# A change to a kernel

A Trainium2 kernel in raw Bass. Each change is traced through the code before it is run; then its result is given, and at the end why.

## The inputs

From the reference program:

~~~python
kernel_name = 'mk_seq_postln_d2_jaxref_r2_342a64'
~~~

The reference program's inputs, by name, type and shape:

~~~text
L0_attn_x: float32 [8, 1024, 512]
L0_attn_Wq: float32 [512, 128]
L0_attn_bq: float32 [128]
L0_attn_Wk: float32 [512, 128]
L0_attn_bk: float32 [128]
L0_attn_Wv: float32 [512, 128]
L0_attn_bv: float32 [128]
L0_attn_Wa: float32 [512, 1]
L0_attn_ba: float32 [1]
L0_attn_Wb: float32 [512, 1]
L0_attn_bb: float32 [1]
L0_attn_Wg: float32 [512, 128]
L0_attn_bg: float32 [128]
L0_attn_Wo: float32 [128, 512]
L0_attn_bo: float32 [512]
L0_ffn_qweights: int32 [6, 512, 512]
L0_ffn_scales: float32 [6, 512, 32]
L0_ffn_biases: float32 [6, 512]
L0_ffn_lora_a: float32 [6, 32, 512]
L0_ffn_lora_b: float32 [6, 512, 32]
L0_ffn_ln_gamma: float32 [3, 512]
L0_ffn_ln_beta: float32 [3, 512]
L1_attn_Wq: float32 [512, 512]
L1_attn_Wkv: float32 [512, 128]
L1_attn_Wk: float32 [128, 512]
L1_attn_Wv: float32 [128, 0]
L1_attn_Wo: float32 [512, 512]
L1_attn_q_g: float32 [32]
L1_attn_k_g: float32 [32]
L1_ffn_U1: float32 [512, 128]
L1_ffn_V1: float32 [128, 2048]
L1_ffn_b1: float32 [2048]
L1_ffn_U2: float32 [2048, 128]
L1_ffn_V2: float32 [128, 512]
L1_ffn_b2: float32 [512]
~~~

## The kernel

This version passes the check below. Parts that the changes do not touch are left out, as marked.

~~~python
from contextlib import ExitStack
import concourse.bass as bass
from concourse import mybir
F32 = mybir.dt.float32
F32R = mybir.dt.float32r
I32 = mybir.dt.int32
U8 = mybir.dt.uint8
ALU = mybir.AluOpType
ACT = mybir.ActivationFunctionType
P = 128
LN_EPS = 1e-5
LO_ROW = 32
def wait(eng, sem, value):
    if isinstance(value, int) and value <= 0:
        return
    eng.wait_ge(sem, value)
# ... lines 17 to 23 left out
def delta_rule_layer(nc, x, w, consts, masks, x1):
# ... lines 25 to 27 left out
    GB = 4
    GROUPS = batches // GB
    CHUNKS = steps // P
    LEVELS = P.bit_length() - 1
# ... lines 32 to 35 left out
    with nc.cleanup_on_exit(), ExitStack() as ctx:
# ... lines 37 to 45 left out
        minus_half = sb("minus_half", [P, GB])
        eps = sb("eps", [P, GB])
        ident = ident4[:, 0, :]
# ... lines 49 to 61 left out
        khat = per_group("khat", [P, GB, P])
        bv = per_group("bv", [P, GB, P])
        qkT = per_group("qkT", [P, GB, 3, P])
        qkA = per_group("qkA", [P, GB, 2, P])
        DT = per_group("DT", [P, GB, P])
        A = per_group("A", [P, GB, P])
        XZ = per_group("XZ", [P, GB, 2, P])
        S = per_group("S", [P, GB, 2, P])
        xT_hi = sb("xT_hi", [P, GB, KT, P], F32R)
        xT_lo = sb("xT_lo", [P, GB, KT, P], F32R)
        qkv = sb("qkv", [P, GB, 3 * P])
        sq = sb("sq", [P, P])
        ss = sb("ss", [P, GB])
        ss_floor = sb("ss_floor", [P, GB])
        rn = sb("rn", [P, GB])
        rnb = sb("rnb", [P, GB])
        ab = sb("ab", [P, GB, 2])
        kb = sb("kb", [P, GB, P])
# ... lines 80 to 84 left out
        MnT = sb("MnT", [P, GB, P])
        W = [sb(f"W{i}", [P, GB, P]) for i in range(LEVELS)]
# ... lines 87 to 89 left out
        PT = sb("PT", [P, GB, P])
# ... lines 91 to 94 left out
        stats = sb("stats", [P, GB, 6])
# ... lines 96 to 100 left out
        p_tr = [bank("p_tr0"), bank("p_tr1")]
        p_pj = [bank("p_pj0"), bank("p_pj1")]
        p_small = bank("p_small")
        p_wide = bank("p_wide")
        p_pair = [bank("p_pair0"), bank("p_pair1")]
        wide = p_wide[:, :].rearrange("p (s n) -> p s n", s=GB)
        small = p_small[:, :].rearrange("p (s n) -> p s n", s=GB)
        pair = [p[:, :].rearrange("p (s z n) -> p s z n", s=2, z=2) for p in p_pair]
# ... lines 109 to 118 stand in the diff
            Y_ps W_done Z_ps Z_done X_ps X_done inverse_ps inverse_done KS_ps bR_done U_ps UT_ps wU_done UT_done PT_ps PT_done
            S_ps S_done O_ps og_done ogT_ps ogT_hi_done ogT_lo_done attn_ps z_done stats_done mv_done
            veps_done rstd_done x1_done x1_out""".split()
        s_ = {n: sem(n) for n in names}
        x_in_dma = [sem(f"x_in_dma{g}") for g in range(GROUPS)]
        x_res_dma = [sem(f"x_res_dma{g}") for g in range(GROUPS)]
# ... lines 125 to 140 stand in the diff
                    if what in pieces and not recurrence:
                        pieces[what](c, g, i)
                    elif what in pieces and prior is not None:
                        pieces[what](*prior, i)
            preparation(0, 0, None)
            preparation(0, 1, (0, 0))
            with eng.Fori(1, CHUNKS) as c:
                preparation(c, 0, (c - 1, 1))
                preparation(c, 1, (c, 0))
            for what, i, recurrence in ORDER:
                if what in pieces and recurrence:
                    pieces[what](CHUNKS - 1, 1, i)
        @block.sync
        def _(sp):
# ... lines 155 to 157 left out
            sp.dma_start(mask[:, :, :], masks.rearrange("p (l n) -> p l n", l=LEVELS)).then_inc(s_["mask_in"], 16)
# ... lines 159 to 162 left out
            def store(c, g):
                wait(sp, s_["x1_done"], GB * (GROUPS * c + g + 1))
                sp.dma_start(rows(x1, c, g), z[:, :, :]).then_inc(s_["x1_out"], 16)
            with sp.Fori(0, CHUNKS - 1) as c:
                for g in range(GROUPS):
                    wait(sp, s_["xT_ps"], GB * (GROUPS * c + g + 1))
# ... lines 169 to 172 left out
            for g in range(GROUPS):
                store(CHUNKS - 1, g)
            sp.wait_ge(s_["x1_out"], 16 * GROUPS * CHUNKS)
        @block.gpsimd
        def _(pool):
            nc.gpsimd.memset(w_ab[:, :, :].bitcast(F32), 0.0).then_inc(s_["w_ab_zero"], 1)
            nc.gpsimd.memset(minus_half[:, :], -0.5).then_inc(s_["filled"], 1)
# ... lines 180 to 184 left out
            nc.gpsimd.memset(a_first[:, :, :], 0.0).then_inc(s_["filled"], 1)
            for g in range(GROUPS):
                nc.gpsimd.memset(S[g][:, :, :, :], 0.0).then_inc(s_["filled"], 1)
            pool.wait_ge(s_["consts_in"], 16)
# ... lines 189 to 209 stand in the diff
                pool.wait_ge(s_["veps_done"], done)
                nc.gpsimd.tensor_tensor(rstd[:, s:s + 1], veps[:, s:s + 1], minus_half[:, s:s + 1], ALU.pow).then_inc(s_["rstd_done"], 1)
            def residual(s):
                def piece(c, g, _):
                    if s == 0:
                        pool.wait_ge(x_res_dma[g], 16 * c + 16)
# ... lines 216 to 222 stand in the diff
                act.dma_start(w_st[:, :, j * P:(j + 1) * P], w[name].rearrange("(k p) c -> p k c", p=P)).then_inc(s_["w_in"], 16)
            for j, name in enumerate(("Wa", "Wb")):
                act.dma_start(w_st[:, :, PROJ + j:PROJ + j + 1], w[name].rearrange("(k p) c -> p k c", p=P), allow_slow_non_contiguous=True).then_inc(s_["w_in"], 16)
            act.dma_start(wo_st[:, :], w["Wo"]).then_inc(s_["w_in"], 16)
            at = 0
            for name in ("bq", "bk", "bv", "bg"):
                size = w[name].shape[0]
                act.dma_start(b_all[:, at:at + size], w[name].unsqueeze(0).to_broadcast([P, size])).then_inc(s_["b_in"], 16)
                at += size
            act.dma_start(bo_all[:, :], w["bo"].unsqueeze(0).to_broadcast([P, dim])).then_inc(s_["bo_in"], 16)
            for row, name in enumerate(("ba", "bb")):
                act.dma_start(b_ab[row:row + 1, :], w[name].unsqueeze(0)).then_inc(s_["b_in"], 16)
            act.wait_ge(s_["w_in"], 16 * 7)
            nc.scalar.activation(w_hi[:, :, :], w_st[:, :, :], ACT.Copy).then_inc(s_["w_hi_done"], 1)
            nc.scalar.activation(wo_hi[:, :], wo_st[:, :], ACT.Copy).then_inc(s_["w_hi_done"], 1)
            act.wait_ge(s_["b_in"], B_IN)
            act.wait_ge(s_["bank_written"], 2)
            def seed(c, g, s):
                n = GROUPS * c + g
                if s < 2:
                    wait(act, s_["z_done"], GB * (n - 1) - 1 + s)
                else:
                    act.wait_ge(s_["proj_done"], GB * n + s - 1)
                nc.scalar.activation(p_pj[s % 2][:, :], b_all[:, :], ACT.Copy).then_inc(s_["seeded"], 1)
            def xT(c, g, s):
# ... lines 248 to 259 stand in the diff
                act.wait_ge(s_["ab_ps"], GROUPS * c + g + 1)
                nc.scalar.activation(ab_low[:, :, :], p_ab_parts[LO_ROW:, :, :], ACT.Copy).then_inc(s_["ab_low_done"], 1)
                act.wait_ge(s_["ab_sum_done"], GROUPS * c + g + 1)
                nc.scalar.activation(ab_row[:, :, :], ab_sum[:, :, :], ACT.Sigmoid, bias=b_ab[:, :]).then_inc(s_["ab_row_done"], 1)
                nc.scalar.activation(a_rest[:, :, 1:], ab_sum[:, :, 1:], ACT.Sigmoid, bias=b_ab[:, :]).then_inc(s_["ab_row_done"], 1)
            def decay(c, g, _):
                act.wait_ge(s_["abT_ps"], GROUPS * c + g + 1)
                nc.scalar.activation(ab[:, :, :], p_ab, ACT.Copy).then_inc(s_["ab_done"], 1)
# ... lines 268 to 278 stand in the diff
            def Y(c, g, i):
                for h in range(2):
                    act.wait_ge(s_["Z_ps"], 2 * ((LEVELS - 1) * (GROUPS * c + g) + i - 1) + h + 1)
                    nc.scalar.activation(XZ[g][:, 2 * h:2 * h + 2, 1, :], pair[h][:, :, 1, :], ACT.Copy).then_inc(s_["Z_done"], 1)
            def X(c, g, i):
                for h in range(2):
                    act.wait_ge(s_["X_ps"], 2 * ((LEVELS - 2) * (GROUPS * c + g) + i - 1) + h + 1)
                    nc.scalar.activation(XZ[g][:, 2 * h:2 * h + 2, 0, :], pair[h][:, :, 0, :], ACT.Copy).then_inc(s_["X_done"], 1)
            def inverse(c, g, _):
# ... lines 288 to 294 stand in the diff
            nc.vector.tensor_tensor(w_lo[:, :, :], w_st[:, :, 0:PROJ], as_f32(w_hi[:, :, 0:PROJ]), ALU.subtract).then_inc(s_["w_lo_done"], 1)
            dve.wait_ge(s_["w_ab_zero"], 1)
            nc.vector.tensor_copy(w_ab[:, :, 0:2], w_st[:, :, PROJ:]).then_inc(s_["w_ab_done"], 1)
            nc.vector.tensor_tensor(w_ab[:, :, LO_ROW:], w_st[:, :, PROJ:], as_f32(w_hi[:, :, PROJ:]), ALU.subtract).then_inc(s_["w_ab_done"], 1)
# ... lines 299 to 301 left out
            def xT(c, g, s):
                dve.wait_ge(s_["xT_hi_done"], GB * (GROUPS * c + g) + s + 1)
                nc.vector.tensor_tensor(xT_lo[:, s, :, :], tr4[s % 2], as_f32(xT_hi[:, s, :, :]),
                                        ALU.subtract).then_inc(s_["xT_lo_done"], 1)
# ... lines 306 to 336 stand in the diff
                wait_apart(dve, s_["M_ps"], GROUPS * c + g + 1, settled)
                nc.vector.copy_predicated(W[0][:, :, :], mask[:, 0:1, :].to_broadcast([P, GB, P]), wide).then_inc(s_["W0_done"], 1)
            def Y(c, g, i):
                for h in range(2):
                    wait_apart(dve, s_["Y_ps"], 2 * ((LEVELS - 1) * (GROUPS * c + g) + i - 1) + h + 1, settled)
                    nc.vector.copy_predicated(W[i][:, 2 * h:2 * h + 2, :], mask[:, i:i + 1, :].to_broadcast([P, 2, P]),
# ... lines 343 to 349 stand in the diff
                dve.wait_ge(s_["U_ps"], GROUPS * c + g + 1)
                nc.vector.tensor_tensor(wU[:, :, :], pair4[0], DT[g][:, :, P - 1:P].to_broadcast([P, GB, P]), ALU.mult).then_inc(s_["wU_done"], 1)
            def PT_(c, g, _):
                dve.wait_ge(s_["PT_ps"], GROUPS * c + g + 1)
                nc.vector.tensor_tensor(PT[:, :, :], wide, DT[g][:, :, :], ALU.mult).then_inc(s_["PT_done"], 1)
            def O(c, g, _):
                n = GROUPS * c + g
                dve.wait_ge(s_["O_ps"], n + 1)
                nc.vector.tensor_tensor(og[:, :, :], small, gate[g][:, :, :], ALU.mult).then_inc(s_["og_done"], 1)
                for s in range(GB):
                    dve.wait_ge(s_["S_ps"], 2 * n + s // 2 + 1)
                    nc.vector.scalar_tensor_tensor(S[g][:, s, :, :], S[g][:, s, :, :], A[g][:, s, P - 1:P], pair[s // 2][:, s % 2, :, :],
                                                   ALU.mult, ALU.add).then_inc(s_["S_done"], 1)
            def ogT(c, g, _):
                dve.wait_ge(s_["ogT_hi_done"], GROUPS * c + g + 1)
                nc.vector.tensor_tensor(ogT_lo[:, :, :], small, as_f32(ogT_hi[:, :, :]), ALU.subtract).then_inc(s_["ogT_lo_done"], 1)
            def z_(c, g, s):
                n = GROUPS * c + g
                if s == 0:
                    dve.wait_ge(s_["res_done"], GB * n + GB)
# ... lines 370 to 375 stand in the diff
                nc.vector.bn_aggr(mv[:, s, :], stats[:, s, :]).then_inc(s_["mv_done"], 1)
            def norm(c, g, s):
                done = GB * (GROUPS * c + g) + s + 1
                dve.wait_ge(s_["mv_done"], done)
# ... lines 380 to 387 stand in the diff
            pe.wait_ge(s_["filled"], FILLED)
            mm = nc.tensor.matmul
            for i in range(2):
                mm(p_pj[i][:, :], ident, ident4[:, :, :].rearrange("p s n -> p (s n)"), start=True, stop=True).then_inc(s_["bank_written"], 1)
            def xT(c, g, s):
# ... lines 393 to 397 left out
                for k in range(KT):
                    last = nc.tensor.transpose(tr4[s % 2][:, k, :], x_in[g][:, s, k * P:(k + 1) * P], ident)
                last.then_inc(s_["xT_ps"], 1)
            def proj(c, g, s):
                n = GROUPS * c + g
                if isinstance(n, int) and n == s == 0:
                    pe.wait_ge(s_["w_lo_done"], 2)
                pe.wait_ge(s_["xT_lo_done"], GB * n + s + 1)
                pe.wait_ge(s_["seeded"], GB * n + s + 1)
                out, cols = p_pj[s % 2][:, :], slice(0, PROJ)
                for k in range(KT):
                    mm(out, xT_hi[:, s, k, :], w_hi[:, k, cols], start=False, stop=False, skip_group_check=True)
                    mm(out, xT_hi[:, s, k, :], w_lo[:, k, cols], start=False, stop=False, skip_group_check=True)
                    last = mm(out, xT_lo[:, s, k, :], w_hi[:, k, cols], start=False, stop=k == KT - 1, skip_group_check=True)
# ... lines 412 to 418 stand in the diff
                for k in range(KT):
                    mm(p_ab_parts, w_ab[:, k, :], xT_hi[:, :, k, :], start=k == 0, stop=False, skip_group_check=True)
                    last = mm(p_ab_row, w_ab[:, k, 0:2], xT_lo[:, :, k, :], start=False, stop=k == KT - 1, skip_group_check=True)
                last.then_inc(s_["ab_ps"], 1)
            def decay(c, g, _):
                n = GROUPS * c + g
                settled = (s_["filled"], FILLED)
                if not (isinstance(n, int) and n == 0):
                    wait_apart(pe, s_["PT_done"], n, settled)
                wait_apart(pe, s_["ab_row_done"], 2 * n + 2, settled)
                for s in range(GB):
                    last = nc.tensor.transpose(p_ab[:, s, :], ab_row[:, s, :], ident[0:2, 0:2])
# ... lines 431 to 451 stand in the diff
                pe.wait_ge(s_["MnT_done"], n + 1)
                pe.wait_ge(s_["scan_done"], 2 * n + 2)
                for s in range(GB):
                    last = nc.tensor.transpose(wide[:, s, :], MnT[:, s, :], ident)
                last.then_inc(s_["M_ps"], 1)
            def Y(c, g, i):
                n = GROUPS * c + g
                if i == 1:
                    pe.wait_ge(s_["W0_done"], n + 1)
                    wait(pe, s_["S_done"], GB * n)
                for h in range(2):
                    if i > 1:
                        pe.wait_ge(s_["X_done"], 2 * ((LEVELS - 2) * n + i - 2) + h + 1)
                    X = W[0] if i == 1 else XZ[g][:, :, 0, :]
                    for s in (2 * h, 2 * h + 1):
                        last = mm(halves[h][:, s % 2, :], MnT[:, s, :], X[:, s, :], start=True, stop=True)
                    last.then_inc(s_["Y_ps"], 1)
                    for s in (2 * h, 2 * h + 1):
                        last = nc.tensor.transpose(pair[h][:, s % 2, 1, :], X[:, s, :], ident)
                    last.then_inc(s_["Z_ps"], 1)
            def X(c, g, i):
                e = 2 * ((LEVELS - 1) * (GROUPS * c + g) + i - 1)
                for h in range(2):
                    pe.wait_ge(s_["Z_done"], e + h + 1)
                    pe.wait_ge(s_["W_done"], e + h + 1)
                    for s in (2 * h, 2 * h + 1):
                        last = mm(pair[h][:, s % 2, 0, :], XZ[g][:, s, 1, :], W[i][:, s, :], start=True, stop=True)
                    last.then_inc(s_["X_ps"], 1)
            def inverse(c, g, i):
                e = 2 * ((LEVELS - 1) * (GROUPS * c + g) + i - 1)
                for h in range(2):
                    pe.wait_ge(s_["Z_done"], e + h + 1)
                    pe.wait_ge(s_["W_done"], e + h + 1)
                    for s in (2 * h, 2 * h + 1):
                        last = mm(pair[h][:, s % 2, 0, :], W[i][:, s, :], XZ[g][:, s, 1, :], start=True, stop=True)
                    last.then_inc(s_["inverse_ps"], 1)
            def KS(c, g, _):
                n = GROUPS * c + g
                pe.wait_ge(s_["qkA_done"], n + 1)
                wait(pe, s_["S_done"], GB * (n - 1))
                for s in range(GB):
                    last = mm(wide[:, s, :], qkA[g][:, s, 1, :], S[g][:, s, 1, :], start=True, stop=True)
                last.then_inc(s_["KS_ps"], 1)
            def U(c, g, _):
# ... lines 496 to 498 left out
                for s in range(GB):
                    last = mm(pair4[1][:, s, :], bR[:, s, :], XZ[g][:, s, 1, :], start=True, stop=True)
                last.then_inc(s_["UT_ps"], 1)
                for s in range(GB):
                    last = mm(pair4[0][:, s, :], XZ[g][:, s, 1, :], bR[:, s, :], start=True, stop=True)
                last.then_inc(s_["U_ps"], 1)
            def PT_(c, g, _):
                pe.wait_ge(s_["UT_done"], GROUPS * c + g + 1)
                for s in range(GB):
                    last = mm(wide[:, s, :], UT[:, s, :], qkT[g][:, s, 0, :], start=True, stop=True)
# ... lines 509 to 516 stand in the diff
                for s in range(GB):
                    last = mm(small[:, s, :], PT[:, s, :], khat[g][:, s, :], start=False, stop=s == GB - 1, skip_group_check=True)
                last.then_inc(s_["O_ps"], 1)
            def S_(c, g, _):
                n = GROUPS * c + g
                pe.wait_ge(s_["wU_done"], n + 1)
                for s in range(GB):
                    mm(pair[s // 2][:, s % 2, 0, :], wU[:, s, :], khat[g][:, s, :], start=True, stop=True)
                    last = mm(pair[s // 2][:, s % 2, 1, :], khat[g][:, s, :], wU[:, s, :], start=True, stop=True)
                    if s % 2:
                        last.then_inc(s_["S_ps"], 1)
            def ogT(c, g, _):
                pe.wait_ge(s_["og_done"], GROUPS * c + g + 1)
                for s in range(GB):
                    last = nc.tensor.transpose(small[:, s, :], og[:, s, :], ident)
                last.then_inc(s_["ogT_ps"], 1)
            def attn(c, g, s):
                n = GROUPS * c + g
# ... lines 535 to 540 stand in the diff
                mm(out, ogT_lo[:, s, :], wo_hi[:, :], start=False, stop=True).then_inc(s_["attn_ps"], 1)
            run(pe, {"xT": xT, "ab": ab_, "proj": proj, "decay": decay, "qkT": qkT_, "kk": kk, "M": M, "Y": Y, "X": X, "inverse": inverse,
                     "KS": KS, "U": U, "PT": PT_, "S": S_, "O": O, "ogT": ogT, "attn": attn})
def quantised_mlp_layer(nc, x1, w, consts, x3):
    rows_total, dim = x1.shape
    KT = dim // P
    LAYERS, _, RANK = w["lora_b"].shape
    GROUPS = w["scales"].shape[2]
    BLOCKS = LAYERS // 2
    R = 512
    RT = R // P
    STREAMS = 2
# ... lines 553 to 555 left out
    with nc.cleanup_on_exit(), ExitStack() as ctx:
# ... lines 557 to 563 left out
        ident = sb("ident", [P, P])
# ... lines 565 to 576 left out
        with ExitStack() as prep:
# ... lines 578 to 585 left out
            names = """small_in la_in b_in unit_done lbT_ps lbT_done
                dequant_done lbT_now_done lora_ps w_done wT_ps W_hi_done W_lo_done""".split()
# ... lines 588 to 594 left out
            def _(sp):
                sp.dma_start(ident[:, :], consts[:, 0:P]).then_inc(s_["small_in"], 16)
                sp.dma_start(lb[:, :, :, :], w["lora_b"].rearrange("l (k p) r -> p l k r", p=P)).then_inc(s_["small_in"], 16)
                sp.dma_start(scale[:, :, :, :], w["scales"].rearrange("l (k p) g -> p l k g", p=P)).then_inc(s_["small_in"], 16)
                def layer(l):
                    for k in range(KT):
                        wait(sp, s_["dequant_done"], KT * l - KT + k + 1)
# ... lines 602 to 608 left out
            def _(act):
                act.dma_start(la[:, :, :], w["lora_a"].rearrange("l r d -> r l d")).then_inc(s_["la_in"], 16)
                for i, l in enumerate(BIAS_LAYERS):
                    act.dma_start(b_all[:, i, :], w["biases"][l:l + 1, :].to_broadcast([P, dim])).then_inc(s_["b_in"], 16)
# ... lines 613 to 616 left out
                for l in range(LAYERS):
                    act.wait_ge(s_["lbT_ps"], l + 1)
                    nc.scalar.activation(lbT[:, l, :], lora_bank[l % 2][0:RANK, :], ACT.Copy).then_inc(s_["lbT_done"], 1)
                def lora_of(l):
                    wait(act, s_["lora_ps"], KT * l)
                    nc.scalar.activation(lbT_now[:, :].unsqueeze(1), lbT[:, bass.ds(l, 1), :], ACT.Copy).then_inc(s_["lbT_now_done"], 1)
                def high_parts(l):
                    for k in range(KT):
                        act.wait_ge(s_["wT_ps"], KT * l + k + 1)
                        nc.scalar.activation(W_hi[:, bass.ds(l, 1), :, k * P:(k + 1) * P], wT_bank[k][:, :].rearrange("p (l k n) -> p l k n", l=1, k=KT),
                                             ACT.Copy).then_inc(s_["W_hi_done"], 1)
# ... lines 628 to 634 left out
            def _(dve):
                dve.wait_ge(*SMALL_IN)
                nc.vector.tensor_scalar(unit[:, :, :, :], scale[:, :, :, :], 1.0 / QUANT_STEP, None, ALU.mult).then_inc(s_["unit_done"], 1)
                dve.wait_ge(s_["unit_done"], 1)
                def dequant(l, k):
                    dve.wait_ge(q_in[k], 16 * l + 16)
                    wait(dve, s_["wT_ps"], KT * l - KT + k + 1)
                    nc.vector.scalar_tensor_tensor(
                        w_row[:, k, :].rearrange("p (g n) -> p g n", g=GROUPS), q_st[:, k, :].rearrange("p (g n) -> p g n", g=GROUPS), QUANT_STEP,
                        unit[:, bass.ds(l, 1), k, :].rearrange("p l g -> p (l g)").unsqueeze(2).to_broadcast([P, GROUPS, dim // GROUPS]),
                        ALU.subtract, ALU.mult).then_inc(s_["dequant_done"], 1)
# ... lines 646 to 667 left out
            def _(pe):
                pe.wait_ge(*SMALL_IN)
                for l in range(LAYERS):
                    wait(pe, s_["lbT_done"], l - 1)
# ... lines 672 to 676 left out
                def lora(l, k):
# ... lines 678 to 681 left out
                    nc.tensor.matmul(lora_bank[k][:, :].unsqueeze(1), lbT_now[:, k * P:(k + 1) * P], la[:, bass.ds(l, 1), :], start=True, stop=True).then_inc(s_["lora_ps"], 1)
                def transposed(l, k):
                    pe.wait_ge(s_["w_done"], KT * l + k + 1)
                    wait(pe, s_["W_lo_done"], KT * l - KT + k + 1)
# ... lines 686 to 703 left out
        stats = per_stream("stats", [P, RT, 6])
# ... lines 705 to 707 left out
        minus_half = sb("minus_half", [P, RT])
        names = """seeded x_out xT_ps h_part h_hi_done h_lo_done h_biased lin_ps stats_done mv_done var_done
            rstd_done lin_read yT_ps gelu_done g_lo_done mlp_ps h_new z_ps z_done x3_done""".split()
        S = [{n: sem(f"{n}_{m}") for n in names} for m in range(STREAMS)]
# ... lines 712 to 715 left out
        ORDER = []
# ... lines 717 to 748 left out
        def moved(order, piece, after):
            order = [p for p in order if p != piece]
# ... lines 751 to 758 left out
        def run(eng, stages, order):
            for what, m, b, i, behind in order:
                if not behind and what in stages:
                    stages[what](0, m, b, i)
            with eng.Fori(1, STEPS) as t:
                for what, m, b, i, behind in order:
                    if what in stages:
                        stages[what](t - behind, m, b, i)
            for what, m, b, i, behind in order:
                if behind and what in stages:
                    stages[what](STEPS - 1, m, b, i)
        PRODUCTS = [piece for piece in ORDER if piece[0] in ("up", "down", "leave")]
        assert len(PRODUCTS) % len(lin) == 0
        lin_of = {piece[:4]: lin[n % len(lin)] for n, piece in enumerate(PRODUCTS)}
        def lin_free(eng, t, *piece):
            n = [p[:4] for p in PRODUCTS].index(piece) - len(lin)
            what, m, b, i, behind = PRODUCTS[n]
# ... lines 776 to 779 left out
            wait(eng, S[m][signal], count)
        SEED_AHEAD = 2
        ORDER_ACT = []
        for n, piece in enumerate(ORDER):
            if piece in PRODUCTS:
                what, m, b, i, behind = PRODUCTS[(PRODUCTS.index(piece) + SEED_AHEAD) % len(PRODUCTS)]
# ... lines 786 to 795 left out
        def _(sp):
            def load(t, m):
                sp.wait_ge(S[m]["z_ps"], RT * t)
                sp.dma_start(x_in[m][:, :, :], rows(x1, t, m)).then_inc(x_in_dma[m], 16)
            def load_residual(t, m):
                sp.wait_ge(S[m]["yT_ps"], KT * BLOCKS * (t + 1))
                sp.dma_start(y[m][:, :, :], rows(x1, t, m)).then_inc(y_in_dma[m], 16)
            def store(t, m):
                sp.wait_ge(S[m]["x3_done"], RT * t + RT)
                sp.dma_start(rows(x3, t, m), y[m][:, :, :]).then_inc(S[m]["x_out"], 16)
# ... lines 806 to 815 left out
            for m in range(STREAMS):
                sp.wait_ge(S[m]["x_out"], 16 * STEPS)
        @block.gpsimd
        def _(pool):
            nc.gpsimd.memset(minus_half[:, :], -0.5).then_inc(filled, 1)
            def scale_of(t, m, b, r, factor, add):
# ... lines 822 to 825 left out
                nc.gpsimd.tensor_scalar(var[m][:, c], v, factor, add, ALU.mult, ALU.add).then_inc(s["var_done"], 1)
                pool.wait_ge(s["var_done"], n)
                nc.gpsimd.tensor_tensor(rstd[m][:, c], var[m][:, c], minus_half[:, c], ALU.pow).then_inc(s["rstd_done"], 1)
# ... lines 829 to 834 left out
        def _(act):
            def enter(t, m, b, k):
                s = S[m]
                act.wait_ge(s["xT_ps"], KT * t + k + 1)
                nc.scalar.activation(h_hi[m][:, k, :], tr[k][:, :], ACT.Copy).then_inc(s["h_hi_done"], 1)
# ... lines 840 to 845 left out
            def down(t, m, b, k):
# ... lines 847 to 851 left out
                nc.scalar.activation(h_hi[m][:, k, :], h(m, k), ACT.Copy).then_inc(s["h_hi_done"], 1)
            def seed(t, m, b, r):
                lin_free(act, t, "up", m, b, r)
                nc.scalar.activation(lin_of["up", m, b, r][:, :], b_all[:, BIAS_LAYERS.index(2 * b), :], ACT.Copy).then_inc(S[m]["seeded"], 1)
# ... lines 856 to 862 left out
        def _(dve):
            dve.wait_ge(filled, 1)
            def split_h(t, m, at, k, src):
                s = S[m]
                dve.wait_ge(s["h_hi_done"], KT * (BLOCKS * t + at) + k + 1)
                nc.vector.tensor_tensor(h_lo[m][:, k, :], src, as_f32(h_hi[m][:, k, :]), ALU.subtract).then_inc(s["h_lo_done"], 1)
            def enter(t, m, b, k):
                split_h(t, m, 0, k, tr[k][:, :])
            def row_stats(t, m, b, r, src):
                s = S[m]
                n = RT * ((BLOCKS + 1) * t + b) + r
                nc.vector.bn_stats(stats[m][:, r, :], src).then_inc(s["stats_done"], 1)
                wait_apart(dve, s["stats_done"], n + 1, (filled, 1))
                nc.vector.bn_aggr(mv[m][:, r, :], stats[m][:, r, :]).then_inc(s["mv_done"], 1)
            def up(t, m, b, r):
# ... lines 878 to 880 left out
                if b == 0 and r == 0:
                    wait(dve, s["x_out"], 16 * t)
                for e in ([r - 1] if r else []) + ([r] if r == RT - 1 else []):
# ... lines 884 to 886 left out
                    nc.vector.tensor_scalar(y[m][:, e, :], lin_of["up", m, b, e][:, :], mv[m][:, e, 0:1], rstd[m][:, e:e + 1],
                                            ALU.subtract, ALU.mult).then_inc(s["lin_read"], 1)
# ... lines 889 to 906 left out
            def leave(t, m, b, r):
# ... lines 908 to 914 left out
                for e in ([r - 1] if r else []) + ([r] if r == RT - 1 else []):
# ... lines 916 to 918 left out
                    nc.vector.tensor_scalar(y[m][:, e, :], y[m][:, e, :], mv[m][:, e, 0:1], rstd[m][:, e:e + 1],
                                            ALU.subtract, ALU.mult).then_inc(s["x3_done"], 1)
            run(dve, {"enter": enter, "up": up, "turn": turn, "down": down, "leave": leave}, ORDER_DVE)
        @block.tensor
        def _(pe):
            mm = nc.tensor.matmul
            def enter(t, m, b, k):
# ... lines 926 to 928 left out
                if m == 0:
                    wait(pe, S[1]["g_lo_done"], KT * (BLOCKS * t - 1) + k + 1)
                else:
                    pe.wait_ge(S[0]["h_lo_done"], KT * BLOCKS * t + k + 1)
# ... lines 933 to 947 left out
            def turn(t, m, b, k):
# ... lines 949 to 951 left out
                if m == 1:
                    pe.wait_ge(S[0]["g_lo_done"], KT * (BLOCKS * t + b) + k + 1)
                elif b > 0:
                    pe.wait_ge(S[1]["g_lo_done"], KT * (BLOCKS * t + b - 1) + k + 1)
                else:
                    pe.wait_ge(S[1]["h_lo_done"], KT * BLOCKS * t + k + 1)
# ... lines 958 to 971 left out
            def down(t, m, b, j):
# ... lines 973 to 975 left out
                down_part(t, m, b, j, range(headed, KT)).then_inc(S[m]["mlp_ps"], 1)
# ... lines 977 to 987 left out
            def leave_residual(t, m, b, r):
                lin_free(pe, t, "leave", m, b, r)
                if r == 0:
                    pe.wait_ge(S[m]["h_biased"], KT * t + KT)
# ... lines 992 to 994 left out
            def leave(t, m, b, r):
# ... lines 996 to 998 left out
                leave_part(t, m, b, r, range(headed, KT)).then_inc(S[m]["z_ps"], 1)
# ... lines 1000 to 1007 left out
def low_rank_mlp_layer(nc, x3, w, consts, out):
# ... lines 1009 to 1013 left out
    RT = R // P
# ... lines 1015 to 1021 left out
    with nc.cleanup_on_exit(), ExitStack() as ctx:
# ... lines 1023 to 1034 left out
        ident = sb("ident", [P, P])
        eps = sb("eps", [P, RT])
        minus_half = sb("minus_half", [P, RT])
# ... lines 1038 to 1050 left out
        stats = sb("stats", [P, RT, 6])
# ... lines 1052 to 1061 left out
        s_ = {n: sem(n) for n in names}
# ... lines 1063 to 1081 left out
        def _(sp):
            sp.dma_start(ident[:, :], consts[:, 0:P]).then_inc(s_["ident_in"], 16)
# ... lines 1084 to 1111 left out
        def _(pool):
            nc.gpsimd.memset(eps[:, :], LN_EPS).then_inc(s_["filled"], 1)
            nc.gpsimd.memset(minus_half[:, :], -0.5).then_inc(s_["filled"], 1)
            pool.wait_ge(*FILLED)
            def scale(t, i, r):
# ... lines 1117 to 1120 left out
                nc.gpsimd.tensor_tensor(rstd[:, r:r + 1], veps[:, r:r + 1], minus_half[:, r:r + 1], ALU.pow).then_inc(s_["rstd_done"], 1)
            def residual(t, i):
                pool.wait_ge(x_res_dma[i], 16 * t + 16)
                for r in range(RT):
                    nc.gpsimd.tensor_tensor(x_res[i][:, r, :], x_res[i][:, r, :], b2_all[:, :], ALU.add).then_inc(s_["res_done"], 1)
            def leave(t, i):
                for r in range(RT):
                    scale(t, i, r)
                for r in range(RT):
                    wait_apart(pool, s_["rstd_done"], RT * (2 * t + i) + r + 1, FILLED)
                    nc.gpsimd.tensor_scalar(z[i][:, r, :], z[i][:, r, :], mv[:, r, 0:1], rstd[:, r:r + 1],
                                            ALU.subtract, ALU.mult).then_inc(s_["x_done"], 1)
# ... lines 1133 to 1141 left out
        def _(act):
            act.dma_start(b1[:, :], w["b1"].rearrange("(k p) -> p k", p=P), allow_slow_non_contiguous=True).then_inc(s_["b1_in"], 16)
            act.dma_start(b2_all[:, :], w["b2"].unsqueeze(0).to_broadcast([P, dim])).then_inc(s_["b2_in"], 16)
            def weight(n):
                act.wait_ge(w_in[n], 16)
                nc.scalar.activation(w_hi[n][:], w_st[n][:], ACT.Copy).then_inc(s_["w_hi_done"], 1)
            def enter(u, k):
                act.wait_ge(s_["xT_ps"], KT * u + k + 1)
                nc.scalar.activation(xT_hi[:, k, :], p_io[k % 2][:, :], ACT.Copy).then_inc(s_["xT_hi_done"], 1)
            def enter_p(u, i):
                act.wait_ge(s_["p_ps"], u + 1)
                nc.scalar.activation(p_hi[i][:, :], p_p[:, :], ACT.Copy).then_inc(s_["p_hi_done"], 1)
            def leave_q(u, i):
                act.wait_ge(s_["g_used"], FT * u + FT)
                nc.scalar.activation(q_hi[:, :], p_q[i][:, :], ACT.Copy).then_inc(s_["q_hi_done"], 1)
# ... lines 1157 to 1182 left out
        def _(dve):
# ... lines 1184 to 1195 left out
            def leave(t, i, r):
                u = 2 * t + i
                n = RT * u + r + 1
                if r == 0:
                    dve.wait_ge(s_["res_done"], RT * u + RT)
                    wait(dve, x_out[i], 16 * t)
# ... lines 1202 to 1204 left out
                if r == 0:
                    wait(dve, s_["x_done"], RT * u)
                nc.vector.bn_stats(stats[:, r, :], z[i][:, r, :]).then_inc(s_["stats_done"], 1)
                wait_apart(dve, s_["stats_done"], n, FILLED)
                nc.vector.bn_aggr(mv[:, r, :], stats[:, r, :]).then_inc(s_["mv_done"], 1)
# ... lines 1210 to 1236 left out
            for r in range(RT):
# ... lines 1238 to 1240 left out
                nc.vector.tensor_scalar(z[1][:, r, :], z[1][:, r, :], mv[:, r, 0:1], rstd[:, r:r + 1],
                                        ALU.subtract, ALU.mult).then_inc(s_["x_done"], 1)
        @block.tensor
        def _(pe):
            mm = nc.tensor.matmul
# ... lines 1246 to 1250 left out
            def enter(t, i, k):
# ... lines 1252 to 1256 left out
                else:
                    wait(pe, s_["z_done"], RT * (u - 1) - 1 + k)
# ... lines 1259 to 1266 left out
            def q_part(u, i, e):
                pe.wait_ge(s_["g_lo_done"], FT * u + e + 1)
                if e == 0:
                    wait(pe, s_["q_lo_done"], u - 1)
# ... lines 1271 to 1339 left out
~~~

## The check

Each version is built for the chip and then run in the instruction-level simulator with its race detector on. The run must end, and the outputs must be finite and agree with the reference within bounds. A version can fail by a data race, a semaphore race, a deadlock, NaN or inf, wrong values, a read of memory that it has not written, or a refusal by the build. The simulator fills memory that was never written with NaN and refuses most reads of bytes that still belong to an earlier tile. The race detector takes semaphore waits and drains, with what follows from them, as order. Queue order serves between TensorE's matmuls and transposes, except in the row-tile case below; on another engine it does not order a compute instruction's write after an earlier compute instruction's read, whatever the distance. It also counts as data races, when nothing orders them, two engines on one PSUM bank and 32-partition quadrant, reads included; two matmuls from different row tiles of one tiling mode into one bank and quadrant; and two Pool instructions in which different Q7 cores both read or both write the same 16 partitions, the cores being counted from each operand's start partition. A wait on an engine's compute instruction covers its earlier compute instructions. Most reads of SBUF or PSUM bytes last written under another tensor's name are refused, padding included.

## Change 1, to the kernel above

~~~diff
--- before.py
+++ after.py
@@ -109,10 +109,10 @@
         pair4 = [p[:, :].rearrange("p (s n) -> p s n", s=GB) for p in p_pair]
         tr4 = [p[:, :].rearrange("p (s n) -> p s n", s=GB) for p in p_tr]
         halves = [p[:, 0:2 * P].rearrange("p (s n) -> p s n", s=2) for p in (p_wide, p_tr[1])]
-        p_ab_row = p_small[0:2, :].rearrange("p (s n) -> p s n", s=GB)
-        p_ab_parts = p_small[0:LO_ROW + 2, :].rearrange("p (s n) -> p s n", s=GB)
-        p_ab = p_small[:, 0:2 * GB].rearrange("p (s z) -> p s z", z=2)
+        p_ab_row = p_tr[0][0:2, :].rearrange("p (s n) -> p s n", s=GB)
+        p_ab_parts = p_tr[0][0:LO_ROW + 2, :].rearrange("p (s n) -> p s n", s=GB)
         p_a0 = p_tr[1][:, 0:GB]
+        p_ab = p_tr[1][:, 2 * GB:4 * GB].rearrange("p (s z) -> p s z", z=2)
         names = """consts_in mask_in w_ident w_in b_in bo_in res_done w_hi_done w_lo_done w_ab_zero w_ab_done ab_low_done ab_sum_done bank_written seeded filled
             xT_ps xT_hi_done xT_lo_done ab_ps ab_row_done abT_ps row_zero proj_ps sq_done floor_done proj_done ab_done rn_done kbv_done
             qkT_ps qkT_done abc_ps a_first_done scan_done qkA_done kk_ps MnT_done M_ps W0_done
@@ -125,16 +125,16 @@
         block = ctx.enter_context(nc.Block())
         def rows(dram, c, g):
             return dram[g * GB:(g + 1) * GB, bass.ds(c * P, P), :].rearrange("b p d -> p b d")
-        ORDER = [
-            ("xT", 0, False), ("xT", 1, False), ("KS", 0, True), ("proj", 0, False), ("U", 0, True),
-            ("xT", 2, False), ("proj", 1, False), ("PT", 0, True), ("xT", 3, False), ("S", 0, True),
-            ("ab", 0, False), ("proj", 2, False), ("proj", 3, False), ("decay", 0, False), ("O", 0, True),
-            ("qkT", 0, False), ("ogT", 0, True), ("kk", 0, False), ("attn", 0, True), ("M", 0, False),
-            ("attn", 1, True), ("Y", 1, False), ("z", 0, True), ("X", 1, False)]
-        for i in range(2, LEVELS):
-            ORDER += [("Y", i, False)]
-            ORDER += [("attn", i, True)] * (i < GB) + [("z", i - 1, True)] * (i - 1 < GB) + [("norm", i - 2, True)] * (i - 2 < GB)
-            ORDER += [("X" if i < LEVELS - 1 else "inverse", i, False)]
+        def order(text):
+            pieces = []
+            for word in text.split():
+                what, i = word.rstrip("'").split(".")
+                pieces.append((what, int(i), word.endswith("'")))
+            return pieces
+        ORDER = order("""
+            xT.0 xT.1 KS.0' proj.0 sq.0 copy.0 U.0' xT.2 proj.1 sq.1 copy.1 PT.0' xT.3 S.0' O.0' ab.0 root.0 proj.2 sq.2 copy.2 ogT.0' decay.0 kh.0
+            proj.3 sq.3 root.1 qkT.0 copy.3 qkT.1 attn.0' A.0 kh.1 kk.0 qkT.2 qkT.3 qkA.0 attn.1' bv.0 z.0' kk.1 attn.2' z.1' MnT.0 M.0 attn.3' W0.0
+            Y.1 z.2' X.1 Y.2 z.3' stats.0' X.2 Y.3 stats.1' norm.0' X.3 Y.4 stats.2' norm.1' X.4 Y.5 stats.3' norm.2' X.5 Y.6 norm.3' inverse.6""")
         def run(eng, pieces):
             def preparation(c, g, prior):
                 for what, i, recurrence in ORDER:
@@ -189,21 +189,25 @@
             for i in range(LEVELS):
                 nc.gpsimd.tensor_copy(W[i][:, :, :], ident4[:, :, :]).then_inc(s_["w_ident"], 1)
             pool.wait_ge(s_["filled"], FILLED)
-            def decay(c, g, _):
-                n = GROUPS * c + g
-                pool.wait_ge(s_["floor_done"], n + 1)
-                nc.gpsimd.tensor_tensor(rn[:, :], ss_floor[:, :], minus_half[:, :], ALU.pow).then_inc(s_["rn_done"], 1)
-                pool.wait_ge(s_["rn_done"], 2 * n + 1)
+            def root(c, g, h):
+                n = GROUPS * c + g
+                half = slice(2 * h, 2 * h + 2)
+                pool.wait_ge(s_["floor_done"], 2 * n + h + 1)
+                nc.gpsimd.tensor_tensor(rn[:, half], ss_floor[:, half], minus_half[:, half], ALU.pow).then_inc(s_["rn_done"], 1)
+            def kh(c, g, h):
+                n = GROUPS * c + g
+                half = slice(2 * h, 2 * h + 2)
+                pool.wait_ge(s_["rn_done"], 4 * n + 2 * h + 1)
                 pool.wait_ge(s_["ab_done"], n + 1)
-                nc.gpsimd.tensor_tensor(rnb[:, :], rn[:, :], ab[:, :, 1], ALU.mult).then_inc(s_["rn_done"], 1)
-            def qkT_(c, g, _):
+                nc.gpsimd.tensor_tensor(rnb[:, half], rn[:, half], ab[:, half, 1], ALU.mult).then_inc(s_["rn_done"], 1)
+            def qkA_(c, g, _):
                 n = GROUPS * c + g
                 pool.wait_ge(s_["qkT_done"], GB * n + GB)
                 pool.wait_ge(s_["scan_done"], 2 * n + 2)
                 nc.gpsimd.tensor_tensor(
                     qkA[g][:, :, :, :], qkT[g][:, :, 0:2, :],
                     A[g][:, :, :].unsqueeze(2).to_broadcast([P, GB, 2, P]), ALU.mult).then_inc(s_["qkA_done"], 1)
-            def z_(c, g, s):
+            def stats_(c, g, s):
                 done = GB * (GROUPS * c + g) + s + 1
                 pool.wait_ge(s_["mv_done"], done)
                 nc.gpsimd.tensor_tensor(veps[:, s:s + 1], mv[:, s, 1:2], eps[:, s:s + 1], ALU.add).then_inc(s_["veps_done"], 1)
@@ -216,7 +220,7 @@
                     nc.gpsimd.tensor_tensor(x_res[g][:, s, :], x_res[g][:, s, :], bo_all[:, :], ALU.add).then_inc(s_["res_done"], 1)
                 return piece
             pool.wait_ge(s_["bo_in"], 16)
-            run(pool, {"KS": residual(0), "U": residual(1), "PT": residual(2), "S": residual(3), "decay": decay, "qkT": qkT_, "z": z_})
+            run(pool, {"KS": residual(0), "U": residual(1), "PT": residual(2), "S": residual(3), "root": root, "kh": kh, "qkA": qkA_, "stats": stats_})
         @block.scalar
         def _(act):
             for j, name in enumerate(("Wq", "Wk", "Wv", "Wg")):
@@ -248,12 +252,13 @@
                 act.wait_ge(s_["xT_ps"], GB * (GROUPS * c + g) + s + 1)
                 nc.scalar.activation(xT_hi[:, s, :, :], tr4[s % 2], ACT.Copy).then_inc(s_["xT_hi_done"], 1)
                 seed(c, g, s)
-            def proj(c, g, s):
+            def square(c, g, s):
                 n = GROUPS * c + g
                 act.wait_ge(s_["proj_ps"], GB * n + s + 1)
                 wait(act, s_["sq_done"], GB * n + s)
                 nc.scalar.activation(sq[:, :], p_pj[s % 2][:, P:2 * P], ACT.Square,
                                      accum_out=ss[:, s:s + 1]).then_inc(s_["sq_done"], 1)
+            def copy_(c, g, s):
                 nc.scalar.activation(qkv[:, s, :], p_pj[s % 2][:, 0:3 * P], ACT.Copy)
                 nc.scalar.activation(gate[g][:, s, :], p_pj[s % 2][:, 3 * P:4 * P], ACT.Sigmoid).then_inc(s_["proj_done"], 1)
             def ab_(c, g, _):
@@ -268,11 +273,10 @@
             def U(c, g, _):
                 act.wait_ge(s_["UT_ps"], GROUPS * c + g + 1)
                 nc.scalar.activation(UT[:, :, :], pair4[1], ACT.Copy).then_inc(s_["UT_done"], 1)
-            def qkT_(c, g, _):
-                for s in range(GB):
-                    act.wait_ge(s_["qkT_ps"], GB * (GROUPS * c + g) + s + 1)
-                    nc.scalar.activation(qkT[g][:, s, :, :], p_tr[s % 2][:, 0:3 * P].rearrange("p (j n) -> p j n", j=3),
-                                         ACT.Copy).then_inc(s_["qkT_done"], 1)
+            def qkT_(c, g, s):
+                act.wait_ge(s_["qkT_ps"], GB * (GROUPS * c + g) + s + 1)
+                nc.scalar.activation(qkT[g][:, s, :, :], p_tr[s % 2][:, 0:3 * P].rearrange("p (j n) -> p j n", j=3),
+                                     ACT.Copy).then_inc(s_["qkT_done"], 1)
             def ogT(c, g, _):
                 act.wait_ge(s_["ogT_ps"], GROUPS * c + g + 1)
                 nc.scalar.activation(ogT_hi[:, :, :], small, ACT.Copy).then_inc(s_["ogT_hi_done"], 1)
@@ -288,7 +292,7 @@
                 for h in range(2):
                     act.wait_ge(s_["inverse_ps"], 2 * (GROUPS * c + g) + h + 1)
                     nc.scalar.activation(XZ[g][:, 2 * h:2 * h + 2, 1, :], pair[h][:, :, 0, :], ACT.Copy).then_inc(s_["inverse_done"], 1)
-            run(act, {"xT": xT, "ab": ab_, "decay": decay, "proj": proj, "U": U, "qkT": qkT_, "ogT": ogT, "Y": Y, "X": X, "inverse": inverse})
+            run(act, {"xT": xT, "ab": ab_, "decay": decay, "sq": square, "copy": copy_, "U": U, "qkT": qkT_, "ogT": ogT, "Y": Y, "X": X, "inverse": inverse})
         @block.vector
         def _(dve):
             dve.wait_ge(s_["w_hi_done"], 2)
@@ -306,31 +310,38 @@
             def ab_(c, g, _):
                 dve.wait_ge(s_["ab_low_done"], GROUPS * c + g + 1)
                 nc.vector.tensor_tensor(ab_sum[:, :, :], p_ab_row, ab_low[:, :, :], ALU.add).then_inc(s_["ab_sum_done"], 1)
+            def root(c, g, h):
+                n = GROUPS * c + g
+                half = slice(2 * h, 2 * h + 2)
+                dve.wait_ge(s_["sq_done"], GB * n + 2 * h + 2)
+                nc.vector.tensor_scalar(ss_floor[:, half], ss[:, half], 1e-24, None, ALU.max).then_inc(s_["floor_done"], 1)
             def decay(c, g, _):
                 n = GROUPS * c + g
-                dve.wait_ge(s_["sq_done"], GB * n + GB)
-                nc.vector.tensor_scalar(ss_floor[:, :], ss[:, :], 1e-24, None, ALU.max).then_inc(s_["floor_done"], 1)
                 dve.wait_ge(s_["abc_ps"], n + 1)
                 nc.vector.tensor_copy(a_first[:, :, 0], p_a0).then_inc(s_["a_first_done"], 1)
                 nc.vector.tensor_tensor_scan(DT[g][:, :, :].rearrange("p s n -> p (s n)"), p_wide[:, :],
                                              ident4[:, :, :].rearrange("p s n -> p (s n)"), 0.0, ALU.mult, ALU.add).then_inc(s_["scan_done"], 1)
-                dve.wait_ge(s_["proj_done"], GB * n + GB)
-                dve.wait_ge(s_["rn_done"], 2 * n + 2)
-                k = qkv[:, :, P:2 * P]
-                nc.vector.tensor_tensor(kb[:, :, :], k, rnb[:, :].unsqueeze(2).to_broadcast([P, GB, P]), ALU.mult).then_inc(s_["kbv_done"], 1)
-                nc.vector.tensor_tensor(khat[g][:, :, :], k, rn[:, :].unsqueeze(2).to_broadcast([P, GB, P]), ALU.mult).then_inc(s_["kbv_done"], 1)
-            def qkT_(c, g, _):
+            def kh(c, g, h):
+                n = GROUPS * c + g
+                half = slice(2 * h, 2 * h + 2)
+                dve.wait_ge(s_["proj_done"], GB * n + 2 * h + 2)
+                dve.wait_ge(s_["rn_done"], 4 * n + 2 * h + 2)
+                k = qkv[:, half, P:2 * P]
+                nc.vector.tensor_tensor(kb[:, half, :], k, rnb[:, half].unsqueeze(2).to_broadcast([P, 2, P]), ALU.mult).then_inc(s_["kbv_done"], 1)
+                nc.vector.tensor_tensor(khat[g][:, half, :], k, rn[:, half].unsqueeze(2).to_broadcast([P, 2, P]), ALU.mult).then_inc(s_["kbv_done"], 1)
+            def A_(c, g, _):
                 n = GROUPS * c + g
                 dve.wait_ge(s_["a_first_done"], n + 1)
                 nc.vector.tensor_tensor_scan(A[g][:, :, :].rearrange("p s n -> p (s n)"), p_wide[:, :],
                                              a_first[:, :, :].rearrange("p s n -> p (s n)"), 0.0, ALU.mult, ALU.add).then_inc(s_["scan_done"], 1)
+            def bv_(c, g, _):
                 nc.vector.tensor_tensor(bv[g][:, :, :], qkv[:, :, 2 * P:3 * P], ab[:, :, 1:2].to_broadcast([P, GB, P]), ALU.mult).then_inc(s_["kbv_done"], 1)
-            def kk(c, g, _):
-                n = GROUPS * c + g
-                dve.wait_ge(s_["kk_ps"], n + 1)
+            def MnT_(c, g, _):
+                n = GROUPS * c + g
+                dve.wait_ge(s_["kk_ps"], 2 * n + 2)
                 dve.wait_ge(s_["scan_done"], 2 * n + 1)
-                nc.vector.scalar_tensor_tensor(MnT[:, :, :], tr4[0], -1.0, DT[g][:, :, :], ALU.mult, ALU.mult).then_inc(s_["MnT_done"], 1)
-            def M(c, g, _):
+                nc.vector.scalar_tensor_tensor(MnT[:, :, :], small, -1.0, DT[g][:, :, :], ALU.mult, ALU.mult).then_inc(s_["MnT_done"], 1)
+            def W0(c, g, _):
                 if isinstance(c, int) and (c, g) == (0, 0):
                     dve.wait_ge(s_["w_ident"], LEVELS)
                     dve.wait_ge(s_["mask_in"], 16)
@@ -343,7 +354,7 @@
                                               halves[h]).then_inc(s_["W_done"], 1)
             def KS(c, g, _):
                 n = GROUPS * c + g
-                dve.wait_ge(s_["kbv_done"], 3 * n + 3)
+                dve.wait_ge(s_["kbv_done"], 5 * n + 5)
                 dve.wait_ge(s_["KS_ps"], n + 1)
                 nc.vector.tensor_tensor(bR[:, :, :], bv[g][:, :, :], wide, ALU.subtract).then_inc(s_["bR_done"], 1)
             def U(c, g, _):
@@ -370,6 +381,8 @@
                     wait(dve, s_["x1_out"], 16 * n)
                 dve.wait_ge(s_["attn_ps"], GB * n + s + 1)
                 nc.vector.tensor_tensor(z[:, s, :], p_pj[s % 2][:, :], x_res[g][:, s, :], ALU.add).then_inc(s_["z_done"], 1)
+            def stats_(c, g, s):
+                n = GROUPS * c + g
                 dve.wait_ge(s_["z_done"], GB * n + s + 1)
                 nc.vector.bn_stats(stats[:, s, :], z[:, s, :]).then_inc(s_["stats_done"], 1)
                 wait_apart(dve, s_["stats_done"], GB * n + s + 1, settled)
@@ -380,8 +393,8 @@
                 dve.wait_ge(s_["rstd_done"], done)
                 nc.vector.tensor_scalar(z[:, s, :], z[:, s, :], mv[:, s, 0:1], rstd[:, s:s + 1],
                                         ALU.subtract, ALU.mult).then_inc(s_["x1_done"], 1)
-            run(dve, {"xT": xT, "ab": ab_, "decay": decay, "qkT": qkT_, "kk": kk, "M": M, "Y": Y, "KS": KS, "U": U, "PT": PT_, "O": O,
-                      "ogT": ogT, "z": z_, "norm": norm})
+            run(dve, {"xT": xT, "ab": ab_, "root": root, "decay": decay, "kh": kh, "A": A_, "bv": bv_, "MnT": MnT_, "W0": W0, "Y": Y, "KS": KS, "U": U, "PT": PT_, "O": O,
+                      "ogT": ogT, "z": z_, "stats": stats_, "norm": norm})
         @block.tensor
         def _(pe):
             pe.wait_ge(s_["consts_in"], 16)
@@ -412,7 +425,6 @@
                 last.then_inc(s_["proj_ps"], 1)
             def ab_(c, g, _):
                 n = GROUPS * c + g
-                wait(pe, s_["ogT_lo_done"], n - 1)
                 pe.wait_ge(s_["xT_lo_done"], GB * n + GB)
                 if isinstance(n, int) and n == 0:
                     pe.wait_ge(s_["w_ab_done"], 2)
@@ -431,21 +443,24 @@
                 last.then_inc(s_["abT_ps"], 1)
                 mm(p_wide[:, :], row_a[:, :], a_rest[:, :, :].rearrange("p s n -> p (s n)"), start=True, stop=True)
                 mm(p_a0, row_a[:, :], ab_row[:, :, 0], start=True, stop=True).then_inc(s_["abc_ps"], 1)
-            def qkT_(c, g, _):
-                n = GROUPS * c + g
-                pe.wait_ge(s_["kbv_done"], 3 * n + 2)
-                pe.wait_ge(s_["a_first_done"], n + 1)
-                for s in range(GB):
-                    if s >= 2:
-                        pe.wait_ge(s_["qkT_done"], GB * n + s - 1)
-                    for j, src in enumerate((qkv[:, s, 0:P], kb[:, s, :], khat[g][:, s, :])):
-                        last = nc.tensor.transpose(p_tr[s % 2][:, j * P:(j + 1) * P], src, ident)
-                    last.then_inc(s_["qkT_ps"], 1)
-            def kk(c, g, _):
-                n = GROUPS * c + g
-                pe.wait_ge(s_["qkT_done"], GB * n + GB)
-                for s in range(GB):
-                    last = mm(tr4[0][:, s, :], qkT[g][:, s, 2, :], qkT[g][:, s, 1, :], start=True, stop=True)
+            def qkT_(c, g, s):
+                n = GROUPS * c + g
+                if s % 2 == 0:
+                    pe.wait_ge(s_["kbv_done"], 5 * n + s + 2)
+                if s == 0:
+                    pe.wait_ge(s_["ab_sum_done"], n + 1)
+                if s == 1:
+                    pe.wait_ge(s_["a_first_done"], n + 1)
+                if s >= 2:
+                    pe.wait_ge(s_["qkT_done"], GB * n + s - 1)
+                for j, src in enumerate((qkv[:, s, 0:P], kb[:, s, :], khat[g][:, s, :])):
+                    last = nc.tensor.transpose(p_tr[s % 2][:, j * P:(j + 1) * P], src, ident)
+                last.then_inc(s_["qkT_ps"], 1)
+            def kk(c, g, h):
+                n = GROUPS * c + g
+                pe.wait_ge(s_["qkT_done"], GB * n + 2 * h + 2)
+                for s in (2 * h, 2 * h + 1):
+                    last = mm(small[:, s, :], qkT[g][:, s, 2, :], qkT[g][:, s, 1, :], start=True, stop=True)
                 last.then_inc(s_["kk_ps"], 1)
             def M(c, g, _):
                 n = GROUPS * c + g
@@ -509,8 +524,6 @@
                 last.then_inc(s_["PT_ps"], 1)
             def O(c, g, _):
                 n = GROUPS * c + g
-                if not isinstance(n, int) or n < GROUPS * CHUNKS - 1:
-                    pe.wait_ge(s_["ab_done"], n + 2)
                 for s in range(GB):
                     mm(small[:, s, :], qkA[g][:, s, 0, :], S[g][:, s, 0, :], start=s == 0, stop=False, skip_group_check=True)
                 pe.wait_ge(s_["PT_done"], n + 1)
@@ -535,6 +548,8 @@
                 pe.wait_ge(s_["ogT_lo_done"], n + 1)
                 if s >= 2:
                     pe.wait_ge(s_["z_done"], GB * n + s - 1)
+                elif not isinstance(n, int) or n < GROUPS * CHUNKS - 1:
+                    pe.wait_ge(s_["proj_done"], GB * n + GB + s + 3)
                 out = p_pj[s % 2][:, :]
                 mm(out, ogT_hi[:, s, :], wo_hi[:, :], start=True, stop=False)
                 mm(out, ogT_hi[:, s, :], wo_lo[:, :], start=False, stop=False)
~~~

### Trace

1. Hunks, in order.
   - PSUM views: `p_ab_row` and `p_ab_parts` move from `p_small` to `p_tr[0]`. `p_ab` moves from `p_small` to columns 8..15 of `p_tr[1]`, beside `p_a0` (columns 0..3).
   - `ORDER` becomes a written list; it adds the pieces sq, copy, root, kh, A, bv, MnT, W0, qkA and stats.
   - Pool: decay splits into `root` (h=0,1) and `kh` (h=0,1) on `rn`, `rnb`, `rn_done`, `floor_done`; qkT becomes `qkA`, z becomes `stats`.
   - ACT: proj splits into `square` and `copy_`; qkT goes one s at a time.
   - DVE: root, decay, kh, A, bv, MnT, W0; `kbv_done` is now 5 per group, `kk_ps` 2; MnT reads `small`. KS waits 5n+5. z and stats split.
   - PE: the `ogT_lo_done` wait leaves `ab_`; qkT and kk split; kk writes `small`; O loses its `ab_done` wait; attn gains a `proj_done` wait.

2. Pool/DVE counts. Pool order is root.0, kh.0, root.1, kh.1, each adding 1 to `rn_done`. For n=0 the values are 1, 2, 3, 4. Pool kh.0 waits 1, kh.1 waits 3; DVE kh.h waits 2 and 4. For n=5: 21, 22, 23, 24 against 4n+2h+2 = 22 and 24. `floor_done` runs 2n+1, 2n+2 and Pool waits `2 * n + h + 1`. DVE root.h waits `sq_done` 4n+2h+2, which ACT gives through sq.0..3. These agree.

3. `kbv_done`. DVE order is kh.0, root.1, A, kh.1, bv, so the values are 5n+2, 5n+4, 5n+5. PE waits `5 * n + s + 2` at s=0 (5n+2) and s=2 (5n+4); KS waits 5n+5. `kk_ps` gives 2n+1, 2n+2 and MnT waits 2n+2. All correct.

4. Could the small operands be overwritten early? `rn` and `rnb` of group n+1 are written by Pool after `floor_done`, which DVE raises after kh.1 of group n on its own queue. `ss` and `qkv` are rewritten by ACT after `proj_ps` of n+1, which PE raises after `xT_lo_done` of n+1, later on DVE than kh, root and bv of n. `ab` is rewritten after `abT_ps`, which follows PE's wait on `PT_done` n, a DVE instruction issued after the previous group's bv; DVE kh.1 had waited for Pool's `rnb`. These close.

5. `p_pj`. attn.0' of n writes `p_pj[0]`, whose last reader is copy.2 of n+1; the new wait is `GB * n + GB + s + 3`, so for n=0, s=0 it is 7, the count after copy.2 of group 1. For s=1 it is 8, after copy.3. On ACT, copy.3 stands behind qkT.0, whose transposes precede attn.1' on PE, so no cycle. In the final recurrence the wait is skipped; `ogT_lo_done` n+1 covers z.2 and z.3 of the previous group on DVE. Seeds of s≥2 wait for copy s-2, already issued on ACT.

6. `p_small`. It now holds kk, O and ogT. kk.0 of n follows attn.0' of n-1 on PE, which waited on `ogT_lo_done`, the last read. O' of n follows M's wait on `MnT_done`, the read of kk. The `ab_done` wait removed from O protected the old `p_ab` in this bank, which has left. That removal is harmless.

7. `p_tr[0]`. `ab_` waits `xT_lo_done` 4n+4, so xT.2 has been read. ACT reads partitions 32..33, then DVE reads 0..1 after `ab_low_done`. qkT.0 waits `ab_sum_done` n+1. kk.1 waits `qkT_done` 4n+4 before the next xT.0. Lines 393 to 397 of xT are left out, but the kk.1 wait already orders this bank.

8. `p_tr[1]` inside decay. xT.3 is read before decay, by `ab_`'s wait. Then PE executes, in order:
   - four transposes into `p_ab`, the last with `last.then_inc(s_["abT_ps"], 1)`;
   - `mm(p_wide[:, :], row_a[:, :], a_rest...)`;
   - `mm(p_a0, row_a[:, :], ab_row[:, :, 0], start=True, stop=True).then_inc(s_["abc_ps"], 1)`.

   ACT's decay is `act.wait_ge(s_["abT_ps"], ...)` and then `nc.scalar.activation(ab[:, :, :], p_ab, ACT.Copy)`. Is anything holding the `p_a0` matmul until this read ends? PE has no wait between the `abT_ps` increment and that matmul; `ab_done` is not waited on there. In the other direction, ACT waits for `abT_ps` only, not `abc_ps`.

   Trip n=0: `abT_ps` reaches 1; ACT may read bytes 32..63 of the bank on all 128 partitions while PE writes bytes 0..15 of the same bank on all 128. The bytes are disjoint, yet the PSUM page of the Trainium skill says disjoint columns of one bank and quadrant still collide between two engines, with reads counted. Formerly `p_ab` lay in `p_small`, so the two never shared a bank. The suspicion stands.

9. Does DVE add a second pair? DVE decay waits `abc_ps` n+1 and executes `nc.vector.tensor_copy(a_first[:, :, 0], p_a0)`, a read of `p_tr[1]`. Neither that copy nor the ACT read of `p_ab` waits for the other: DVE reaches `ab_done` only in kh.0 through `rn_done`, after the copy. So ACT and DVE reads of one bank are also unordered, in all four quadrants.

10. The later write is sound: qkT.1 waits `a_first_done`, and qkT.0 before it waited `kbv_done` 5n+2, which reaches `ab_done` through Pool's `rn_done`. That covers qkT.1 but neither pair above.

11. Deadlock check. The PE sequence ab, proj.2, ogT', decay, proj.3, qkT.0, qkT.1, attn.0' meets DVE's O', ab, root.0, ogT', decay, kh.0 and ACT's ab, sq.2, copy.2, ogT', decay, sq.3, qkT.0 in compatible order. S' precedes O' on PE, and DVE's O needs `S_ps`, so it proceeds. z.0' and z.1' precede MnT on DVE and need attn.0', attn.1', which precede M on PE. No cycle appears.

12. Weighing. Counts, buffer reuse and progress hold. The fault is the placement of `p_ab` in the bank of `p_a0`: ACT's read against PE's `p_a0` matmul, and ACT's read against DVE's `p_a0` copy. Both lack an ordering in the very first group and in every later one, whatever the timing. The forecast is a data race reported as a PSUM bank conflict on `p_tr[1]`.

Verdict before the run: it fails with a data race (chance of passing: 4 in 100).

### Result

The version failed with a data race.

~~~text
PsumBankConflict: PSUM bank conflict (core 0): Activation READ(delta_p_tr1) and the earlier PE WRITE(delta_p_tr1) both use PSUM bank 1, partitions 0-31, and nothing orders them: the earlier instruction is PE instruction #68 and engine Activation is only synchronized with PE instructions through #66.
Prior Instruction I-1797 :  PE Matmult out=[dt.float32@delta_p_tr1_set:[[512, 128], [1, 4]]] in=[dt.float32@delta_ab_row_set:[[512, 2], [128, 4]], dt.float32@delta_row_a_set:[[128, 2], [1, 128]]] start_tensor_calc=True stop_tensor_calc=True tile_size=(32, 128) tile_position=(0, 0)  update:S[delta_abc_ps]++1
Current Instruction I-393 : ACT Activation wait:S[delta_abT_ps]>=1 out=[dt.float32@delta_ab_set:[[8, 128], [1, 8]]] in=[dt.float32@delta_p_tr1_set+8:[[512, 128], [1, 8]], 0, 1, 0] func=ActivationFunctionType.Copy  update:S[delta_ab_done]++1
~~~

## Trying a fix

Steps 8 and 9 found it. The current instruction is ACT's `p_ab` read after `delta_abT_ps` >= 1; the prior is PE #68, the `p_a0` matmul raising `delta_abc_ps`, while ACT is synchronized through #66. PE must wait for `ab_done` first, which also orders DVE's copy.

~~~diff
--- before.py
+++ after.py
@@ -443,4 +443,5 @@
                 last.then_inc(s_["abT_ps"], 1)
                 mm(p_wide[:, :], row_a[:, :], a_rest[:, :, :].rearrange("p s n -> p (s n)"), start=True, stop=True)
+                pe.wait_ge(s_["ab_done"], n + 1)
                 mm(p_a0, row_a[:, :], ab_row[:, :, 0], start=True, stop=True).then_inc(s_["abc_ps"], 1)
             def qkT_(c, g, s):
~~~

ACT's read ends before the `p_a0` matmul, and DVE's copy follows through `abc_ps`. ACT adds one to `ab_done` per group, so n + 1 fits. ACT's decay needs only `abT_ps`, already given, and the pieces before it need only earlier PE work, so no cycle arises. The next increment follows a later PE transpose. A second fault hidden in the large reordering is the main risk. Chance of passing: 88 in 100.

The patched version passed the check.

The pass confirms that the `ab_done` wait orders ACT's read before the `p_a0` matmul and, through `abc_ps`, before DVE's copy; it was not run on a chip. It cures the fault and gives up that matmul's overlap with the read. The forecast's "need only earlier PE work" is false: ACT's `ab` also waits for DVE's `ab_sum_done`; PE's `decay` has already waited for `ab_row_done`, which follows it.

## Why change 1 failed

The deciding rule, given by the check and by the Trainium skill's PSUM page, goes by bank and 32-partition quadrant, not by column. Before the change the two views lay in different banks, so PE needed no wait between them. A chip would be exposed too: that page reports that overlapping TensorE writes and ScalarE reads raise `PSUM_COLLISION` and mostly return wrong data. Actual overlap in this kernel was not run.

The trace in hindsight. Steps 8 and 9 decided it, and both hold. Recounting gives `rn_done` 22 and 24 at n=5, `proj_done` 7 and 8 for attn at n=0, and `kbv_done` 5n+2, 5n+4, 5n+5, all as written. Step 9's pair, ACT's read of `p_ab` against DVE's `tensor_copy` of `p_a0`, follows from the code but was not reported; in the patched version the `ab_done` wait and then `abc_ps` order it. That version's pass supports the count, reuse and deadlock steps under the checker, with the added wait in place. Step 7 names left-out lines in xT but rests on the printed kk.1 wait.

To carry over. When PSUM views are repacked into another bank, list every access of each view now sharing that bank and quadrant, and check that semaphore waits or drains, directly or through a chain, order each cross-engine pair, two reads included, even where the columns are disjoint; an increment on an earlier matmul or transpose does not cover later matmuls.
